# A change to a kernel

A Trainium2 kernel in raw Bass. Each change is traced through the code before it is run; then its result is given, and at the end why.

## The inputs

The reference program's inputs, by name, type and shape:

~~~text
L0_attn_x: float32 [2, 2048, 256]
L0_attn_w_qkv: float32 [768, 256]
L0_attn_b_qkv: float32 [768]
L0_attn_w_o: float32 [256, 256]
L0_attn_b_o: float32 [256]
L0_ffn_W_Q: float32 [256, 256]
L0_ffn_W_K: float32 [256, 256]
L0_ffn_W_O: float32 [256, 256]
L0_ffn_W_inv: float32 [256, 256]
L0_ffn_V_fwd: float32 [8, 256, 64]
L0_ffn_W_fwd: float32 [8, 256, 64]
L0_ffn_U_fwd: float32 [8, 256, 64]
L0_ffn_b_fwd: float32 [8, 256]
L0_ffn_V_inv: float32 [8, 256, 64]
L0_ffn_W_inv_exp: float32 [8, 256, 64]
L0_ffn_U_inv: float32 [8, 256, 64]
L0_ffn_b_inv: float32 [8, 256]
L0_ffn_router_w1: float32 [256, 256]
L0_ffn_router_b1: float32 [256]
L0_ffn_router_w2: float32 [8, 256]
L0_ffn_router_b2: float32 [8]
L0_ffn_alpha_bi: float32 []
L0_ffn_expert_bias: float32 [8]
L1_attn_w_qkv: float32 [256, 768]
L1_attn_b_qkv: float32 [768]
L1_attn_w_out: float32 [256, 256]
L1_attn_b_out: float32 [256]
L1_ffn_weight: float32 [256, 256]
L1_ffn_gate_w: float32 [8, 256]
L1_ffn_lora_U: float32 [8, 16, 256]
L1_ffn_lora_V: float32 [8, 256, 16]
~~~

## The kernel

This version passes the check below. Parts that the changes do not touch are left out, as marked.

~~~python
from contextlib import ExitStack
import concourse.bass as bass
from concourse import mybir
F32 = mybir.dt.float32
F32R = mybir.dt.float32r
BF16 = mybir.dt.bfloat16
I32 = mybir.dt.int32
ALU = mybir.AluOpType
ACT = mybir.ActivationFunctionType
AX = mybir.AxisListType
P = 128
B, T, D, H = 2, 2048, 256, 16
# ... lines 13 to 17 left out
KT = T // P
# ... lines 19 to 22 left out
NG = B * H // G
# ... lines 24 to 37 left out
    last = None
    passes = [(k, s, m) for k in range(n_k) for s, m in ((0, 0), (0, 1), (1, 0))]
    for n, (k, s, m) in enumerate(passes):
        last = nc.tensor.matmul(out, stationary(s, k), moving(m, k), start=start and n == 0,
                                stop=stop and n == len(passes) - 1, skip_group_check=True)
# ... lines 43 to 228 left out
def phase_project(nc, W, S, x_dram, layer):
    first = layer == 0
    NQ, NV = (2, 1) if first else (4, 2)
    with ExitStack() as ctx:
# ... lines 233 to 368 left out
        def _(dve):
# ... lines 370 to 381 left out
            def normalise(i, u):
                c = 2 * i + u
                dve.wait_ge(rstd_ready, c + 1)
                for t in range(TT):
                    nc.vector.tensor_scalar(xn[:, u, t], xn[:, u, t], mean_var[:, u, t, 0:1],
                                            rstd[:, u, t:t + 1], ALU.subtract, ALU.mult).then_inc(xn_ready, 1)
# ... lines 388 to 435 left out
            def chunk_pair(i, more):
                for u in range(2):
                    after = (i, 1) if u == 0 else (i + 1, 0) if more else None
                    rests(i, u, (0, 1))
                    if after:
                        normalise(*after)
# ... lines 442 to 459 left out
            normalise(0, 0)
# ... lines 461 to 625 left out
def phase_attend_full(nc, W, S):
# ... lines 627 to 644 left out
    UNIT_LAG, LAG, LATE, COPY_AT = 1, 24, 1, 2
    def unit_due(p):
        return p * ROUND / NPOS + UNIT_LAG if p < NPOS else 2 * ROUND
    def values_due(v):
        return (v + 1) * ROUND / KT + LAG if v < KT - LATE else 2 * ROUND
# ... lines 650 to 652 left out
    with ExitStack() as ctx:
# ... lines 654 to 744 left out
        def _(dve):
# ... lines 746 to 770 left out
            def normalise(it, o):
                dve.wait_ge(o_turned, it + 1)
                turned = ps_a[:, o + CH:o + 2 * CH].rearrange("p (a h w) -> p a h w", a=TT, h=G)
                nc.vector.reciprocal(recip[:], turned[:, :, :, C]).then_inc(o_recip, 1)
                dve.wait_ge(o_recip, it + 1)
                dve.wait_ge(o_stored, DMA * (it + 1))
                nc.vector.tensor_tensor(o_out[:], turned[:, :, :, 0:C],
                                        recip[:].unsqueeze(3).broadcast_to([P, TT, G, C]), ALU.mult
                                        ).then_inc(o_done, 1)
            def iteration(it, parity, more):
                for p in range(NPOS):
                    if p == TURN:
                        split_maxima(it + 1, bank_of(parity, p))
                        normalise(it, bank_of(parity, p))
# ... lines 785 to 807 left out
            normalise(NIT - 1, bank_of(0, 1))
            normalise(NIT, bank_of(0, 0))
        @block.scalar
        def _(act):
# ... lines 812 to 824 left out
            def copy_output(it):
                act.wait_ge(pv_done, KT * (it + 2))
                act.wait_ge(o_turned, it + 1)
                nc.scalar.activation(oT[:], ps_o[:], ACT.Copy).then_inc(oT_ready, 1)
# ... lines 829 to 838 left out
            with act.Fori(0, NIT // 2 - 1) as i:
                for r in (1, 2):
                    for j in range(NJ):
                        exponential(2 * i + r, r % 2, j)
                        if j == COPY_AT:
                            copy_output(2 * i + r - 1)
            for j in range(NJ):
                exponential(NIT - 1, 1, j)
                if j == COPY_AT:
                    copy_output(NIT - 2)
            copy_output(NIT - 1)
        @block.tensor
        def _(pe):
# ... lines 852 to 869 left out
            def turn_output(it, o):
                pe.wait_ge(oT_ready, it + 1)
                for a in range(TT):
                    last = nc.tensor.transpose(ps_a[:, o + CH + a * P:o + CH + (a + 1) * P],
                                               oT[:, a * P:(a + 1) * P], W["ident"][:])
                last.then_inc(o_turned, 1)
# ... lines 876 to 888 left out
            def add_values(it, r, kt):
                if kt % 4 == 0 and r % NCH == 0:
                    pe.wait_ge(v_loaded[kt // 4], DMA * ((it - r) // NCH + r // NCH + 1))
                if kt == 0:
                    pe.wait_ge(oT_ready, it + 1)
                pe.wait_ge(exp_done, 2 + NJ * it + group_of(G * kt + G - 1) + 1)
                for h in range(G):
                    ring = (STEP * (r % 2) + G * kt + h) % RINGP
                    last = nc.tensor.matmul(ps_o[h * VW:h * VW + VC, :], V[:, kt, h * VC:(h + 1) * VC],
                                            prob[:, ring, :], start=(kt == 0), stop=(kt == KT - 1),
                                            skip_group_check=True)
                last.then_inc(pv_done, 1)
            def iteration(it, r, more, turn, before):
                def unit(p):
                    o = bank_of(r, p)
                    if p == TURN:
                        if more:
                            bank_free(it, p)
                        elif turn:
                            pe.wait_ge(a_done, 2 + NU * NIT)
                        if turn:
                            turn_maxima(it + 1, o)
                            turn_output(it, o)
                        else:
                            pe.wait_ge(o_done, it + 1)
                            turn_output(it, bank_of(0, 1))
                        return
                    step, k = unit_at(p)
                    if (step == 1 and turn) or (step == 2 and more):
                        if k == 0 and (r + 2) % NCH == 0:
                            pe.wait_ge(kq_loaded, HALVES_LOADS * DMA * ((it - r) // NCH + (r + 2) // NCH + 1))
                        bank_free(it, p)
                        if p == TURN + 2:
                            pe.wait_ge(m_low, it + 2)
                            pe.wait_ge(o_done, it + 2)
                        maximum_scores(it + step, r + step, k, o)
                pe.wait_ge(m_loaded, 4 * DMA * (it + 1))
                p, v = 0, -LATE
                for j in range(NJ):
                    scores(it, r, j)
                    until = clock_of(j + 1) if j + 1 < NJ else 2 * ROUND
                    while min(unit_due(p), values_due(v)) < until:
                        if unit_due(p) <= values_due(v):
                            unit(p)
                            p += 1
                            continue
                        if v >= 0:
                            add_values(it, r, v)
                        elif before:
                            add_values(it - 1, r - 1 if r else 2 * NCH - 1, KT + v)
                        v += 1
                assert p == NPOS and v == KT - LATE
            pe.wait_ge(o_clear, 1)
            pe.sem_inc(pv_done, KT)
            pe.wait_ge(q_first, FIRST_LOADS * DMA)
            for k in range(NU):
                if k % (NU // PAIR) == 0:
                    pe.wait_ge(k_first[k // (NU // PAIR)], FIRST_LOADS * DMA)
                pe.wait_ge(a_done, k + 1)
                maximum_scores(0, 0, k, bank_of(0, k))
            pe.wait_ge(kq_loaded, HALVES_LOADS * DMA)
            pe.wait_ge(rows_set, 4 * DMA)
            for p in range(TURN - 2, NPOS):
                bank_free(-1, p)
                if p == TURN:
                    turn_maxima(0, bank_of(1, p))
                    continue
                if p == TURN + 2:
                    pe.wait_ge(m_low, 1)
                maximum_scores(1, 1, unit_at(p)[1], bank_of(1, p))
            for r in range(2 * NCH):
                iteration(r, r, True, True, r > 0)
            for it in range(2 * NCH, NIT - 2 * NCH):
                iteration(it, it % (2 * NCH), True, True, True)
            for r in range(2 * NCH):
                it = NIT - 2 * NCH + r
                iteration(it, r, it < NIT - 2, it < NIT - 1, True)
            for v in range(KT - LATE, KT):
                add_values(NIT - 1, 2 * NCH - 1, v)
            pe.wait_ge(o_done, NIT + 1)
            turn_output(NIT, bank_of(0, 0))
def phase_attend_band(nc, W, S):
    scale = 1.0 / C ** 0.5
    LONG = PAIR * T
    BUFS = 3
    STEPS = NG * KT
    UNITS = NG * KT * PAIR
    HALF_QT = KT // 2
    HALF_UNITS = HALF_QT * PAIR
# ... lines 978 to 984 stand in the diff
    HALF_T = T // 2
    EARLY_LOADS = 2 * PARTS
    LOADS = 3 * PARTS
    def window(t):
        lo, hi = max(0, t * P - REACH), min(T, t * P - REACH + WIN)
        first = lo - (t * P - REACH)
        return lo, hi, first, first + hi - lo
    def unit_of(a):
        g, rest = a // (KT * PAIR), a % (KT * PAIR)
        return g, 2 * (rest // 4), (rest // 2) % PAIR, 1 - rest % 2
    def half_of(a):
        return a // HALF_UNITS
    def turn_behind(a):
        return half_of(a) - 1 if a % HALF_UNITS == 1 and HALF_UNITS < a < UNITS + HALF_UNITS else None
    position = {}
    for a in range(UNITS + 2):
        if a < UNITS:
            position["unit", a] = len(position)
        if turn_behind(a) is not None:
            position["turn", turn_behind(a)] = len(position)
    at_position = {p: what for what, p in position.items()}
    def pieces(s):
        lo, hi, first, _ = window(s % KT)
        out = []
        for c in range(lo // CH, (hi - 1) // CH + 1):
            q0, q1 = max(lo, c * CH), min(hi, (c + 1) * CH)
            touches = [t for t in range(KT) if window(t)[0] < (c + 1) * CH and window(t)[1] > c * CH]
            out.append((NCH * (s // KT) + c, q0 - c * CH, q1 - c * CH, first + q0 - lo,
                        s % KT == touches[0], s % KT == touches[-1]))
        return out
    def ends_at(s):
        return [cc for cc, _, _, _, _, ends in pieces(s) if ends]
    with ExitStack() as ctx:
        n = Names(nc, ctx, "a1")
        K = n.sb("K", [P, BUFS * LONG], F32R)
        Q = n.sb("Q", [P, BUFS * LONG], F32R)
        V = n.sb("V", [P, 2, KT, G * VC])
        prob = n.sb("prob", [P, RING, 2, PAIR, WIN])
        scratch = n.sb("scratch", [P, 2 * BANKS, WIN])
        maxes = n.sb("maxes", [P, 2, 2 * HALF_UNITS])
        neg_max = n.sb("neg_max", [P, 2 * HALF_UNITS])
        m_parts = n.sb("m_parts", [2 * HALF_UNITS, 2, P], F32R)
        oT = n.sb("oT", [P, 2, CH])
        recip = n.sb("recip", [P, 2, TT, G])
        o_out = n.sb("o_out", [P, 2, TT, G, C])
        ps_s = n.ps("ps_s", BANKS * CH)
        ps_a = n.ps("ps_a", BANKS * CH)
        ps_o = n.ps("ps_o", 2 * CH)
        passed = n.sem("passed")
        rows_set = n.sem("rows_set")
        kq_early = n.sem("kq_early")
        kq_loaded = [n.sem(f"kq_loaded{b}") for b in range(BUFS)]
        v_loaded = [n.sem(f"v_loaded{b}") for b in range(2)]
        a_ready = n.sem("a_ready")
        a_done = n.sem("a_done")
        nm_ready = n.sem("nm_ready")
        mT_ready = n.sem("mT_ready")
        m_high = n.sem("m_high")
        m_low = n.sem("m_low")
        m_loaded = n.sem("m_loaded")
        s_ready = n.sem("s_ready")
        exp_done = n.sem("exp_done")
        mask_done = n.sem("mask_done")
        pv_done = n.sem("pv_done")
        oT_ready = n.sem("oT_ready")
        o_turned = n.sem("o_turned")
        o_recip = n.sem("o_recip")
        o_done = n.sem("o_done")
        o_clear = n.sem("o_clear")
        o_stored = [n.sem(f"o_stored{b}") for b in range(2)]
        block = ctx.enter_context(nc.Block())
        def features(which, side, part, g, slot, t0, t1):
            f0 = (g % NG2) * G * C + (2 * slot + side) * C
            return S["halves"][which, g // NG2, part, f0:f0 + C, t0:t1]
        def load_pairs(eng, which, side, g, slot, t0, t1, dst, done):
            if which:
                src = features(1, side, 0, g, slot, t0, t1).unsqueeze(1).broadcast_to([C, 2, t1 - t0])
            else:
                f0 = (g % NG2) * G * C + (2 * slot + side) * C
                src = S["halves"][0, g // NG2, :, f0:f0 + C, t0:t1].rearrange("a c t -> c a t")
# ... lines 1065 to 1110 left out
        def _(sp):
# ... lines 1112 to 1119 left out
            def store_output(cc):
                wait_apart(sp, o_done, cc + 1, passed)
                sp.dma_start(S["att"][cc + 1:cc + 2].rearrange("o (a p) c -> p (o a) c", p=P),
                             o_out[:, cc % 2].rearrange("p a h c -> p a (h c)")).then_inc(o_stored[cc % 2], DMA)
# ... lines 1124 to 1137 left out
                store_maxima(2 * g + 1)
                if g > 0:
                    store_output(NCH * g - 1)
                for k in range(1, PARTS - 1):
                    prefetch(g, k)
                store_output(NCH * g)
                if g + 1 < NG:
                    store_maxima(2 * g + 2)
                prefetch(g, PARTS - 1)
                store_output(NCH * g + 1)
                if 0 < g < NG - 1:
                    wait_apart(sp, pv_done, KT * g, passed)
                    load_v(sp, g + 1)
            store_output(NCH * NG - 2)
            store_output(NCH * NG - 1)
            for b in range(2):
                wait_apart(sp, o_stored[b], DMA * NCH * NG // 2, passed)
        @block.gpsimd
        def _(pool):
            def mask(s):
                lo, hi, first, last = window(s % KT)
                pool.wait_ge(exp_done, 2 * (s + 1))
                left = prob[:, s % RING, :, :, first:P].rearrange("p z s q -> p (z s) q")
                pool.affine_select(out=left, in_=left, compare_op=ALU.is_ge, fill=0.0, base=first,
                                   pattern=[[0, G], [1, P - first]], channel_multiplier=-1).then_inc(mask_done, 1)
                right = prob[:, s % RING, :, :, P:last].rearrange("p z s q -> p (z s) q")
                pool.affine_select(out=right, in_=right, compare_op=ALU.is_ge, fill=0.0, base=0,
                                   pattern=[[0, G], [-1, last - P]], channel_multiplier=1).then_inc(mask_done, 1)
            for s in range(STEPS):
                mask(s)
        @block.vector
        def _(dve):
            def maximum(a):
                g, qt0, slot, side = unit_of(a)
                h, bank = half_of(a), (position["unit", a] % BANKS) * CH
                if a % HALF_UNITS == 0 and h > 1:
                    dve.wait_ge(nm_ready, h - 1)
                wait_apart(dve, a_ready, a + 1, passed)
                for x in range(2):
                    _, _, first, last = window(qt0 + x)
                    k = side * HALF_UNITS + slot * HALF_QT + (qt0 + x) % HALF_QT
                    o = bank + x * WIN
                    nc.vector.tensor_tensor_reduce(scratch[:, (2 * a + x) % (2 * BANKS), first:last], ps_a[:, o + first:o + last],
                                                   W["mask"][:, first:last], 1.0, 3 * NEG, ALU.add, ALU.max,
                                                   maxes[:, h % 2, k:k + 1]).then_inc(a_done, 1)
            def negated(h):
                dve.wait_ge(a_done, 2 * HALF_UNITS * (h + 1))
                if h > 0:
                    dve.wait_ge(mT_ready, h)
                nc.vector.tensor_scalar(neg_max[:], maxes[:, h % 2], -1.0, None, ALU.mult).then_inc(nm_ready, 1)
            def split_maxima(h):
                o = (position["turn", h] % BANKS) * CH
                dve.wait_ge(mT_ready, h + 1)
                if h > 0:
                    dve.wait_ge(m_loaded, M_LOADS * DMA * h)
                turned = ps_a[0:2 * HALF_UNITS, o:o + P]
                nc.vector.tensor_copy(m_parts[:, 0, :], turned).then_inc(m_high, 1)
                dve.wait_ge(m_high, h + 1)
                nc.vector.tensor_tensor(m_parts[:, 1, :], turned, f32(m_parts[:, 0, :]), ALU.subtract
                                        ).then_inc(m_low, 1)
            def normalise(cc):
                dve.wait_ge(o_turned, cc + 1)
                turned = ps_o[:, (cc % 2) * CH:(cc % 2 + 1) * CH].rearrange("p (a h w) -> p a h w", a=TT, h=G)
                nc.vector.reciprocal(recip[:, cc % 2], turned[:, :, :, C]).then_inc(o_recip, 1)
                dve.wait_ge(o_recip, cc + 1)
                if cc > 1:
                    dve.wait_ge(o_stored[cc % 2], DMA * (cc // 2))
                nc.vector.tensor_tensor(o_out[:, cc % 2], turned[:, :, :, 0:C],
                                        recip[:, cc % 2].unsqueeze(3).broadcast_to([P, TT, G, C]), ALU.mult
                                        ).then_inc(o_done, 1)
            def unit(a):
                if a < UNITS:
                    maximum(a)
                    if a % HALF_UNITS == HALF_UNITS - 1:
                        negated(half_of(a))
                if turn_behind(a) is not None:
                    split_maxima(turn_behind(a))
            nc.vector.memset(ps_o[:], 0.0).then_inc(o_clear, 1)
            for a in range(AHEAD):
                unit(a)
# ... lines 1218 to 1226 stand in the diff
                _, _, first, last = window(s % KT)
                act.wait_ge(s_ready, 2 * s + side + 1)
                if s >= RING:
                    act.wait_ge(pv_done, s - RING + 1)
                bank = ((2 * s + side) % BANKS) * CH
                scores = ps_s[:, bank:bank + CH].rearrange("p (r q) -> p r q", r=PAIR)
                nc.scalar.activation(prob[:, s % RING, side, :, first:last], scores[:, :, first:last], ACT.Exp,
                                     scale=scale).then_inc(exp_done, 1)
            def copy_output(cc, s):
                act.wait_ge(pv_done, s + 1)
                if cc > 1:
                    act.wait_ge(o_turned, cc - 1)
                nc.scalar.activation(oT[:, cc % 2], ps_o[:, (cc % 2) * CH:(cc % 2 + 1) * CH], ACT.Copy
                                     ).then_inc(oT_ready, 1)
            load_first(act, 1)
            for side in range(2):
                for row in range(2):
                    r = side * SIDE + ROW_M0 + row
# ... lines 1245 to 1260 stand in the diff
                if p >= BANKS:
                    kind, which = at_position[p - BANKS]
                    if kind == "unit":
                        pe.wait_ge(a_done, 2 * (which + 1))
                    else:
                        pe.wait_ge(m_low, which + 1)
            def maximum_scores(a):
                g, qt0, slot, side = unit_of(a)
                p = position["unit", a]
                if a % (KT * PAIR) == 0:
                    if g == 0:
                        pe.wait_ge(kq_early, EARLY_LOADS * DMA)
                    else:
                        pe.wait_ge(kq_loaded[g % BUFS], loads_of(g) * DMA)
                if a == HALF_UNITS:
                    pe.wait_ge(kq_loaded[0], loads_of(0) * DMA)
                position_free(p)
                base = (g % BUFS) * LONG + slot * T
                rows = slice(side * SIDE, side * SIDE + HALF_ROWS)
                for x in range(2):
                    lo, hi, first, last = window(qt0 + x)
                    o = (p % BANKS) * CH + x * WIN
                    last_mm = nc.tensor.matmul(ps_a[:, o + first:o + last],
                                               Q[rows, query(g, slot, (qt0 + x) * P):][:, 0:P],
                                               K[rows, base + lo:base + hi], start=True, stop=True,
                                               skip_group_check=True)
                last_mm.then_inc(a_ready, 1)
            def turn_maxima(h):
                p = position["turn", h]
                position_free(p)
                pe.wait_ge(nm_ready, h + 1)
                nc.tensor.transpose(ps_a[0:2 * HALF_UNITS, (p % BANKS) * CH:(p % BANKS) * CH + P], neg_max[:],
                                    W["ident"][:]).then_inc(mT_ready, 1)
            def unit(a):
                if a < UNITS:
                    maximum_scores(a)
                if turn_behind(a) is not None:
                    turn_maxima(turn_behind(a))
            def scores(s, side):
                g, kt, u = s // KT, s % KT, 2 * s + side
                lo, hi, first, last = window(kt)
                base = (g % BUFS) * LONG
                if kt == 0 and side == 0:
                    pe.wait_ge(m_loaded, M_LOADS * DMA * (2 * g + 1))
                if kt == HALF_QT - 1 and side == 0:
                    pe.wait_ge(m_loaded, M_LOADS * DMA * (2 * g + 2))
                if u >= BANKS:
                    pe.wait_ge(exp_done, u - BANKS + 1)
                rows = slice(side * SIDE, side * SIDE + ROW_M0 + 2)
                for slot in range(PAIR):
                    o = (u % BANKS) * CH + slot * WIN
                    k0 = base + slot * T + kt * P
                    for q0, q1 in ((lo, min(hi, HALF_T)), (max(lo, HALF_T), hi)):
                        if q0 < q1:
                            c0 = o + first + q0 - lo
                            last_mm = nc.tensor.matmul(ps_s[:, c0:c0 + q1 - q0], K[rows, k0:k0 + P],
                                                       Q[rows, query(g, slot, q0):][:, 0:q1 - q0],
                                                       start=True, stop=True, skip_group_check=True)
                last_mm.then_inc(s_ready, 1)
            def add_values(s):
                g, kt = s // KT, s % KT
                if kt == 0:
                    pe.wait_ge(v_loaded[g % 2], DMA * (g // 2 + 1))
                pe.wait_ge(mask_done, 2 * (s + 1))
                for cc, q0, q1, c0, begins, ends in pieces(s):
                    if begins and cc > 1:
                        pe.wait_ge(o_done, cc - 1)
                    o = (cc % 2) * CH
                    for h in range(G):
                        last_mm = nc.tensor.matmul(ps_o[h * VW:h * VW + VC, o + q0:o + q1],
                                                   V[:, g % 2, kt, h * VC:(h + 1) * VC],
                                                   prob[:, s % RING, h % 2, h // 2, c0:c0 + q1 - q0],
                                                   start=begins, stop=ends, skip_group_check=True)
                last_mm.then_inc(pv_done, 1)
            def turn_output(cc):
                o = (cc % 2) * CH
                pe.wait_ge(oT_ready, cc + 1)
                for a in range(TT):
                    last_mm = nc.tensor.transpose(ps_o[:, o + a * P:o + (a + 1) * P],
                                                  oT[:, cc % 2, a * P:(a + 1) * P], W["ident"][:])
                last_mm.then_inc(o_turned, 1)
            for a in range(AHEAD):
                unit(a)
            pe.wait_ge(rows_set, 4 * DMA)
            pe.wait_ge(o_clear, 1)
            for s in range(STEPS + LAG + 2):
                for side in range(2):
# ... lines 1348 to 1358 stand in the diff
def router_weights_scalar(nc, act, W, step, exp_done):
    act.wait_ge(step, 2)
    nc.scalar.activation(W["logits"][:].rearrange("p b t r e -> p (b t r e)"),
                         W["logits"][:].rearrange("p b t r e -> p (b t r e)"), ACT.Exp
                         ).then_inc(exp_done, 1)
def router_weights_vector(nc, dve, W, top, total, inv, step, exp_done):
    groups = B * KT * 2
    logits = W["logits"][:].rearrange("p b t r e -> p (b t r) e")
    each = lambda x: x.unsqueeze(2).broadcast_to([P, groups, E])
    nc.vector.tensor_reduce(top, logits, AX.X, ALU.max).then_inc(step, 1)
    dve.wait_ge(step, 1)
    nc.vector.tensor_tensor(logits, logits, each(top), ALU.subtract).then_inc(step, 1)
    dve.wait_ge(exp_done, 1)
    nc.vector.tensor_reduce(total, logits, AX.X, ALU.add).then_inc(step, 1)
    dve.wait_ge(step, 3)
    nc.vector.reciprocal(inv, total).then_inc(step, 1)
    dve.wait_ge(step, 4)
    per_token = inv.rearrange("p (b t r) -> p b t r", b=B, r=2)
    nc.vector.tensor_tensor(per_token, per_token,
                            W["inv_n"][:].unsqueeze(1).unsqueeze(3).broadcast_to([P, B, KT, 2]),
                            ALU.mult).then_inc(step, 1)
    dve.wait_ge(step, 5)
    inverse = inv.rearrange("p (t r) -> p t r", r=2)[:, :, 1]
    nc.vector.tensor_scalar(inverse, inverse, W["alpha"][:], None, ALU.mult).then_inc(step, 1)
    dve.wait_ge(step, 6)
    nc.vector.tensor_tensor(logits, logits, each(inv), ALU.mult).then_inc(step, 1)
def load_att(sp, S, att, loaded, i, u):
    for hg in range(NG2):
        slot = (u * NG2 + hg) * NCH + i + 1
        sp.dma_start(att[:, u, :, hg * G * C:(hg + 1) * G * C],
                     S["att"][ds(slot, 1)].rearrange("o (a p) c -> p (o a) c", p=P)).then_inc(loaded, DMA)
def store_and_load(sp, passed, x1_done, stored, x_io, out_dram, load):
    def store(i, u):
        wait_apart(sp, x1_done, 2 + TILES_BODY * i + TT * (u + 1), passed)
        sp.dma_start(out_dram[u, ds(i * CH, CH), :].rearrange("(t p) d -> p t d", p=P), x_io[:, u]
                     ).then_inc(stored[u], DMA)
    load(0, 0)
    load(0, 1)
    with sp.Fori(0, NCH - 1) as i:
        for u in range(2):
            store(i, u)
            wait_apart(sp, stored[u], DMA * (i + 1), passed)
            load(i + 1, u)
    for u in range(2):
        store(NCH - 1, u)
    for u in range(2):
        wait_apart(sp, stored[u], DMA * NCH, passed)
def phase_combine_experts(nc, W, S, x_dram, out_dram):
    with ExitStack() as ctx:
        n_ = Names(nc, ctx, "c0")
        x_io = n_.sb("x_io", [P, 2, TT, D])
        xn = n_.sb("xn", [P, 2, TT, D])
        att = n_.sb("att", [P, 2, TT, D])
        xT = n_.sb("xT", [P, 2, 2, DK, CH], F32R)
        cT = n_.sb("cT", [P, 2, 2, DK, CH], F32R)
        xv = n_.sb("xv", [P, 2 * KR])
        prod = n_.sb("prod", [P, 2 * KR])
        wprod = n_.sb("wprod", [P, 2 * KR])
        pT = n_.sb("pT", [P, 2, 2 * KR], F32R)
        aT = n_.sb("aT", [P, 2, D], F32R)
        wT = n_.sb("wT", [2 * E, P])
        wtile = n_.sb("wtile", [P, TILES_BODY, 2 * E])
        sums = n_.sb("sums", [P, 2, D])
        eg = n_.sb("eg", [P, D])
        gate = n_.sb("gate", [P, 2, D])
        ps_xv = n_.ps("ps_xv", 2 * CH)
        ps_cy = n_.ps("ps_cy", 2 * CH)
        ps_pt = n_.ps("ps_pt", 2 * CH)
        ps_out = n_.ps("ps_out", CH)
        ps_m = n_.ps("ps_m", CH)
        passed = n_.sem("passed")
        loaded = [n_.sem(f"loaded{u}") for u in range(2)]
        stored = [n_.sem(f"stored{u}") for u in range(2)]
        xv_ready = n_.sem("xv_ready")
        cy_ready = n_.sem("cy_ready")
        xv_copied = n_.sem("xv_copied")
        prod_done = n_.sem("prod_done")
        wprod_done = n_.sem("wprod_done")
        m_ready = n_.sem("m_ready")
        pt_ready = n_.sem("pt_ready")
# ... lines 1439 to 1885 left out
        S = {
            "xn": nc.dram_tensor("s_xn", [B, T, D], F32).ap(),
            "x1": nc.dram_tensor("s_x1", [B, T, D], F32).ap(),
            "xT": nc.dram_tensor("s_xT", [B, 2, DK, P, T], F32).ap(),
            "cT": nc.dram_tensor("s_cT", [B, 2, DK, P, T], F32).ap(),
            "halves": nc.dram_tensor("s_halves", [2, B, 2, D, T], F32).ap(),
# ... lines 1892 to 1940 left out
    arrays, I = {}, {}
    for name, a in layouts({k: np.asarray(v) for k, v in inputs.items()}).items():
        arrays[f"in_{name}"] = a
        I[name] = nc.dram_tensor(f"in_{name}", a.shape, mybir.dt.from_np(a.dtype), kind="ExternalInput").ap()
    for pair in ("b_qkv", "b_o"):
        I[pair] = (I[f"{pair}_0"], I[f"{pair}_1"])
# ... lines 1947 to 1950 left out
~~~

## The check

Each version is built for the chip and then run in the instruction-level simulator with its race detector on. The run must end, and the outputs must be finite and agree with the reference within bounds. A version can fail by a data race, a semaphore race, a deadlock, NaN or inf, wrong values, a read of memory that it has not written, or a refusal by the build. The simulator fills memory that was never written with NaN and refuses most reads of bytes that still belong to an earlier tile. The race detector takes semaphore waits and drains, with what follows from them, as order. Queue order serves between TensorE's matmuls and transposes, except in the row-tile case below; on another engine it does not order a compute instruction's write after an earlier compute instruction's read, whatever the distance. It also counts as data races, when nothing orders them, two engines on one PSUM bank and 32-partition quadrant, reads included; two matmuls from different row tiles of one tiling mode into one bank and quadrant; and two Pool instructions in which different Q7 cores both read or both write the same 16 partitions, the cores being counted from each operand's start partition. A wait on an engine's compute instruction covers its earlier compute instructions. Most reads of SBUF or PSUM bytes last written under another tensor's name are refused, padding included.

## Change 1, to the kernel above

~~~diff
--- before.py
+++ after.py
@@ -978,7 +978,7 @@
     AHEAD = 32
     LAG = 3
     BANKS = 3
-    RING = 5
+    RING = 6
     EARLY_K = T // 2 + P
     M_LOADS = 2 * 2
     PARTS = 2 * (PAIR + 1)
@@ -1218,9 +1218,10 @@
             for s in range(STEPS + LAG + 2):
                 for a in (2 * s + AHEAD, 2 * s + AHEAD + 1):
                     unit(a)
-                if 0 <= s - LAG - 1 < STEPS:
-                    for cc in ends_at(s - LAG - 1):
-                        normalise(cc)
+                if s % 2 == 0 and LAG + 1 < s:
+                    for earlier in (s - LAG - 2, s - LAG - 1):
+                        for cc in ends_at(earlier):
+                            normalise(cc)
         @block.scalar
         def _(act):
             def exponential(s, side):
@@ -1245,16 +1246,17 @@
                     act.dma_start(f32(K[r:r + 1, :]), W["ones"][:, 0:BUFS * LONG // P]).then_inc(rows_set, DMA)
             for k in range(PARTS):
                 load_next(act, 1, 1, k)
-            for s in range(STEPS + LAG):
+            for s in range(STEPS + LAG + 1):
                 if s < STEPS:
                     exponential(s, 0)
                     exponential(s, 1)
                     g, k = s // KT, s % KT // 2
                     if s % 2 == 1 and k < PARTS and g + 2 < NG:
                         load_next(act, 1, g + 2, k)
-                if s >= LAG:
-                    for cc in ends_at(s - LAG):
-                        copy_output(cc, s - LAG)
+                if s % 2 == 1 and LAG < s:
+                    for earlier in (s - LAG - 1, s - LAG):
+                        for cc in ends_at(earlier):
+                            copy_output(cc, earlier)
         @block.tensor
         def _(pe):
             def position_free(p):
@@ -1348,11 +1350,13 @@
                     if s < STEPS:
                         scores(s, side)
                     unit(2 * s + AHEAD + side)
-                if 0 <= s - LAG < STEPS:
-                    add_values(s - LAG)
-                if 0 <= s - LAG - 1 < STEPS:
-                    for cc in ends_at(s - LAG - 1):
-                        turn_output(cc)
+                if s % 2 == 1 and LAG < s < STEPS + LAG + 1:
+                    for earlier in (s - LAG - 1, s - LAG):
+                        add_values(earlier)
+                if s % 2 == 0 and LAG + 1 < s:
+                    for earlier in (s - LAG - 2, s - LAG - 1):
+                        for cc in ends_at(earlier):
+                            turn_output(cc)
 TILES_BODY = 2 * TT
 def ahead(i, j, k, more):
     return (i, j + k) if j + k < TILES_BODY else (i + 1, j + k - TILES_BODY) if more else None
~~~

### Trace

1. The hunks in order.
 - Constants: `RING = 5` becomes 6. This resizes `prob`, moves every `s % RING` slot, and changes the `pv_done` wait in `exponential`.
 - Vector loop: `normalise` moves to even s with `LAG + 1 < s`, for steps s-LAG-2 and s-LAG-1. It touches `ps_o`, `recip`, `o_out`, `o_turned`, `o_recip`, `o_done`.
 - Scalar loop: one more trip. `copy_output` moves to odd s with `LAG < s`, for s-LAG-1 and s-LAG. It touches `oT`, `ps_o`, `pv_done`, `oT_ready`.
 - Tensor loop: `add_values` moves to odd s with `LAG < s < STEPS + LAG + 1`, for s-LAG-1 and s-LAG. `turn_output` moves to even s with `LAG + 1 < s`.

2. Shapes. `KT = T // P` is 16. `scores` puts PAIR slots of WIN into one bank of CH = 512 columns. The mask splits at P with slopes that make the band 2·REACH = P wide, so REACH = 64 and WIN = 256. `window(t)` is therefore max(0, 128t-64) to min(2048, 128t+192). Chunk 0 (queries 0 to 511) is touched by kt 0 to 4, chunk 1 by 3 to 8, chunk 2 by 7 to 12 and chunk 3 by 11 to 15. Hence `ends_at` is non-empty at kt 4, 8, 12 and 15, and `begins` holds at kt 0, 3, 7 and 11. STEPS is NG·16, an even number.

3. RING = 6. `act.wait_ge(pv_done, s - RING + 1)` first fires at s = 6 and asks for 1, meant to be `add_values(0)`. At s = 7 it asks for 2. The growth of `prob` per partition is 2·PAIR·WIN elements, 4 KiB if fp32; a total cannot be formed because other tensors and the helper `n.sb` are left out. Are slots in bounds? `s % RING` indexes the dimension that RING sizes, so yes.

4. Tensor loop, which steps are visited? The diff context shows `LAG = 3`. At s = 3, `LAG < s` is false. At s = 5 the tuple `(s - LAG - 1, s - LAG)` is (1, 2). At s = 7 it is (3, 4), at s = 9 it is (5, 6), and a middle trip s = 65 gives (61, 62). The last odd s below STEPS + 4 is STEPS + 3, giving (STEPS-1, STEPS). So `add_values(0)` is never issued, and `add_values(STEPS)`, a step that has no `scores`, is issued.

5. What does the end trip do? For step STEPS, kt = 0, so `pe.wait_ge(v_loaded[g % 2], DMA * (g // 2 + 1))` has g = NG, one group past the last. The next wait, `pe.wait_ge(mask_done, 2 * (s + 1))`, asks for 2·STEPS + 2, while the Pool loop `for s in range(STEPS): mask(s)` increments twice per step, to 2·STEPS at most. That wait alone can never be met. It is certain, but at the very end of the phase; the question is whether something stops earlier.

6. Effect of the missing step on `pv_done`. Each `add_values` increments by 1 at its end. After step 1 the count is 1, after step 2 it is 2, after step 3 it is 3, after step 4 it is 4. The count runs one behind the step index plus one that all waiters use.

7. Scalar engine, first trips. At s = 5, `earlier` is 1, 2 and neither ends a chunk. At s = 6, `exponential(6, ·)` needs `pv_done` 1, supplied by step 1 at the Tensor's s = 5. At s = 7 it needs 2, supplied by step 2. Slot 0 at s = 6 was never read by the Tensor engine, and the write follows `mask(0)`: step 1 waited `mask_done` ≥ 4, past both of mask 0's increments. That reuse is ordered.

8. At Scalar s = 7, after both exponentials of step 7 (`exp_done` = 16), the tuple is (3, 4) and `ends_at(4)` gives cc = 0. `copy_output(0, 4)` begins with `act.wait_ge(pv_done, s + 1)`, which is 5. The fifth increment comes only from `add_values(5)`, placed at Tensor s = 9.

9. Can the Tensor engine get there? At s = 7 it ran scores for units 14 and 15, then steps 3 and 4, leaving `pv_done` = 4. At s = 8 it runs scores for units 16 and 17, which need `exp_done` 14 and 15, both met. Then, even s with 4 < 8, the tuple is (3, 4) and `turn_output(0)` waits `pe.wait_ge(oT_ready, cc + 1)`, that is 1. `oT_ready` rises only from `copy_output(0, 4)`, which waits for `pv_done` 5. The Tensor queue stands at s = 8 before s = 9. Scalar waits on Tensor and Tensor on Scalar.

10. Is there any other source of `pv_done` in this phase? The only increment shown on it here is `last_mm.then_inc(pv_done, 1)` in `add_values`. The left-out lines 1112 to 1119 and 1124 to 1137 are in the sync block and those at 1065 to 1110 hold the rest of the loaders up to that block; the shown wait on `pv_done` in the sync block gives no increment. The earlier phase's `pe.sem_inc(pv_done, KT)` belongs to `phase_attend_full`; here `pv_done = n.sem("pv_done")` is made anew.

11. Could another fault come before that point? The omitted step 0 held chunk 0's `start`, so step 1's matmul runs with `start=False` onto `ps_o`. The Vector `memset(ps_o[:], 0.0)` is waited by `pe.wait_ge(o_clear, 1)`. The Trainium skill's PSUM page states that on trn2 a zero seed without the clearing flag gives the right sum whether the written bit is set or clear, so these bytes are finite and written.

12. Queries 0 to 63 are covered by kt 0 only, since kt 1's window opens at 64. Their sums stay 0, so `reciprocal` would give inf and the product 0·inf would give NaN. That needs `dve.wait_ge(o_turned, 1)`, which follows `turn_output(0)`; it is never reached.

13. Vector loop: even s > 4 gives (1, 2) at 6 and (3, 4) at 8, matching the others. `normalise(0)` stalls at s = 8 with the rest. `unit` calls are unchanged.

14. Operands and engines are unchanged, and for step STEPS the Python code stays in range (`g % 2`, `s % RING`, `kt` = 0), so building the instructions meets no index error.

15. Ranking. The pairs start on the wrong parity for `LAG = 3`: step 0 is dropped. The first consequence on every schedule is the cycle between `copy_output(0, 4)` and `turn_output(0)`, with `pv_done` stuck at 4 against 5. The NaN of step 12 lies behind that cycle, and the impossible `mask_done` wait of step 5 lies at the end. The forecast is a deadlock; the one alternative is a check objecting earlier to the unstarted accumulation, which the zeroed bank makes unlikely.

Verdict before the run: it deadlocks (chance of passing: 2 in 100).

### Result

The version failed with a data race.

~~~text
RaceCondition: Single-core race (core 0)
READ(a1_V) without proper synchronization with prior op WRITE(a1_V) that updates a1_v_loaded0 to 16, but this READ only waited on a1_v_loaded0 >= 0 since its last clear or decrement (55 increments before that are not counted). The prior op is SDMA packets on HWDGE queue of SP (qSPDynamicHW) engines 0,1,2,3,4,5,6,7,8,9,10,11,12,13,14,15 (#639 on engine 0).
Prior Instruction I-16360 :  SP DMACopy out=[dt.float32@a1_V_set:[[2176, 128], [1, 1088]]] in=[dt.float32@s_v_set:[[1088, 128], [1, 1088]]] queue=qSPDynamicHW mode=Copy oob_is_err=True cce_op=AluOpType.bypass single_packet=False ant_dge_precooked=True  update:S[a1_v_loaded0]+=16
Current Instruction I-19515 :  PE Matmult wait:S[a1_mask_done]>=4 out=[dt.float32@a1_ps_o_set+64:[[1024, 17], [1, 256]]] in=[dt.float32@a1_prob_set+1024:[[6144, 128], [1, 256]], dt.float32@a1_V_set+68:[[2176, 128], [1, 17]]] start_tensor_calc=False stop_tensor_calc=False tile_size=(128, 32) tile_position=(0, 0) 
  Fi
~~~

## Trying a fix

The current instruction is the first matmul of `add_values(1)`: `a1_mask_done` >= 4 is 2·(1+1), `a1_V_set+68` is kt 1, and prob offset 1024 is slot 1. The prior write is SP's load of V buffer 0. Only kt 0 waits on `v_loaded[g % 2]`, and with `LAG = 3` the first odd trip, s = 5, takes steps (1, 2). As trace step 4 found, step 0 is skipped, so its wait for 16 is lost, hence ">= 0". The new odd-trip pairing set this off. The message is cut at "Fi". A repair must restore step 0 in `add_values` and end at STEPS-1; aligning pairs as (0, 1), (2, 3) in all three queues does both. Flipping five parity tests would do; `LAG = 4` aligns the same guards, tuples and trip counts in one line.

~~~diff
--- before.py
+++ after.py
@@ -977,5 +977,5 @@
     HALF_UNITS = HALF_QT * PAIR
     AHEAD = 32
-    LAG = 3
+    LAG = 4
     BANKS = 3
     RING = 6
~~~

Values and copies now take (0, 1) at s = 5, turns and normalisation at s = 6; the last pair is (STEPS-2, STEPS-1). Step 0 restores the V wait, `start` and the `pv_done` count. `exponential(6)` needs one value step, issued at s = 5, so six slots suffice. Chunk 2 begins at s = 11, after `turn_output(0)` at s = 10. `prob` does not grow further. The remaining risk is a left-out use of `LAG` or a loader wait, which seems small. Chance of passing: 90 in 100.

The patched version passed the check.

The run confirms that `LAG = 4` cures the fault: step 0 returns with its V wait, and the last pair ends at STEPS-1. It was not run on a chip. "Flipping five parity tests" is wrong: four tests govern `normalise`, `copy_output`, `add_values` and `turn_output`. The pairing and six slots stay; the value steps run one trip later than with pairs starting at s = 4. No other printed place needs mending.

## Why change 1 failed

A wait made once for a group of steps protects the later ones only through queue order behind it. Before the change, `add_values(0)` ran at s = 3 and made group 0's V wait, so kt 1 to 15 needed none. The fault is real on a chip too, where the read could meet bytes that have not landed: the Trainium skill's DMA page makes the completion semaphore the ordering an author has, and nothing in the Tensor queue waits for it before this read. Besides, group 0 loses keys 0 to 127.

The trace in hindsight. Steps 4 and 6 found the dropped `add_values(0)` but followed only its effect on `pv_done`. Step 15 therefore called the cycle the "first consequence on every schedule", which is false: the race comes at Tensor s = 5, the cycle at s = 8.

Step 5 quoted `pe.wait_ge(v_loaded[g % 2], DMA * (g // 2 + 1))`, yet only for the surplus step STEPS. Step 11 then examined step 1's matmul for `ps_o` and its start flag, and passed over its V operand.

The cycle of steps 8 and 9 holds by the printed code (not run). The patched version lacks it: `add_values(4)` and `add_values(5)` run at Tensor s = 9, so `copy_output(0, 4)` at Scalar s = 9 can go on, and `turn_output(0)` comes at s = 10. It also lacks the sums left at zero of step 12 and the surplus step of step 5.

To carry over. When regrouping loop trips drops a step, list every wait that only that step performs, such as one under `if kt == 0:`, and find the first remaining read or write that relied on it before following the counters.
